# A change to a kernel

A Trainium2 kernel in raw Bass. Each change is traced through the code before it is run; then its result is given, and at the end why.

## The inputs

From the reference program:

~~~python
kernel_name = 'mk_gnn_preln_d1_gnn_r8_a7d820'
~~~

The reference program's inputs, by name, type and shape:

~~~text
x: float32 [18750, 64]
src: int32 [318750]
dst: int32 [318750]
edge_weight1: float32 [318750, 1]
L0_gnn_nbW0: float32 [64, 64]
L0_gnn_nbb0: float32 [64]
L0_gnn_selfW0: float32 [64, 64]
L0_gnn_selfb0: float32 [64]
L0_gnn_attW0: float32 [128, 1]
L0_gnn_attb0: float32 [1]
L0_gnn_nbW1: float32 [64, 64]
L0_gnn_nbb1: float32 [64]
L0_gnn_selfW1: float32 [64, 64]
L0_gnn_selfb1: float32 [64]
L0_gnn_attW1: float32 [128, 1]
L0_gnn_attb1: float32 [1]
~~~

## The kernel

This version passes the check below. Parts that the changes do not touch are left out, as marked.

~~~python
import concourse.bass as bass
from concourse import mybir
from contextlib import ExitStack
N, D, E = 18750, 64, 318750
P = 128
HI = -(-N // P)
NP = P * HI
CH = 8
SE = CH * P
RJ = 3
RP = -(-E // (SE * RJ))
NS = RP * RJ
NC = NS * CH
RW = RJ * SE
EP = NS * SE
PAD_ROW = NP
TABLE_ROWS = NP + P
GAMMA, ZETA = -0.45, 1.05
EPS_NOISE, EPS_DEG, EPS_LN = 1e-7, 1e-6, 1e-5
PIECES = 7
PH = HI // PIECES
PW = PH * D
# ... lines 23 to 29 stand in the diff
    row_d = nc.dram_tensor("row_d", (EP,), u16).ap()
# ... lines 31 to 37 stand in the diff
    tab_d = [[nc.dram_tensor(f"tab_d{L}_{k}", (TABLE_ROWS, D), f32).ap() for k in range(CH)] for L in range(2)]
    ctx = ExitStack()
    with ctx:
        def sb(name, shape, dt):
            return ctx.enter_context(nc.sbuf_tensor(name, shape, dt))
        def sem(name):
            return ctx.enter_context(nc.semaphore(name))
        cur = sb("cur", [P, HI * D], f32)
        work = sb("work", [P, HI * D], f32)
        rowf = sb("rowf", [P, NC], f32)
# ... lines 48 to 50 left out
        coli = sb("coli", [P, NC], i32)
        logit = sb("logit", [P, NC], f32)
        ga = sb("ga", [P, NC], f32)
        gb = sb("gb", [P, NC], f32)
        ones_lo = sb("ones_lo", [P, 2, SE], bf16)
        lo_bc = sb("lo_bc", [P, 2, SE], u16)
        row_bc = sb("row_bc", [P, 2, SE], u16)
# ... lines 58 to 64 stand in the diff
        trash = sb("trash", [P, 1], f32)
        ident = sb("ident", [P, P], f32)
        earlier = sb("earlier", [P, P], f32)
        W = [sb(f"W{L}", [D, 2 * D], f32) for L in range(2)]
        bias = [sb(f"bias{L}", [P, 1], f32) for L in range(2)]
        att = [sb(f"att{L}", [P, 2], f32) for L in range(2)]
        attb = [sb(f"attb{L}", [P, 1], f32) for L in range(2)]
        ab = sb("ab", [P, HI, 2], f32)
        abs3 = sb("abs3", [P, 3, 2, HI], bf16)
        abr = sb("abr", [P, 2, HI], f32)
# ... lines 75 to 98 stand in the diff
        B = [cur[0:RP, i * RW:(i + 1) * RW] for i in range(3)]
        U = [t[0:RP, 0:RW // 2].bitcast(u16) for t in (logit, ga, gb, rowf)]
        OB = [t[:, 0:2 * CH * HI].rearrange("p (h k n) -> p h k n", h=2, k=CH) for t in Y]
        OAw = [t[:, 2400:2400 + 2 * SE].rearrange("p (h k n) -> p h k n", h=2, k=CH) for t in Y]
        OA = [t[:, 4480:4480 + SE].bitcast(bf16).rearrange("p (h k n) -> p h k n", h=2, k=CH) for t in Y]
        s_pad, s_const, s_w, s_x = sem("s_pad"), sem("s_const"), sem("s_w"), sem("s_x")
        s_row, s_col, s_nz = sem("s_row"), sem("s_col"), sem("s_nz")
        s_u16, s_scr = sem("s_u16"), sem("s_scr")
# ... lines 107 to 113 stand in the diff
        s_oh = [sem("s_oh_r"), sem("s_oh_c")]
        s_g = [sem("s_g_r"), sem("s_g_c")]
        s_sel = [sem("s_sel_r"), sem("s_sel_c")]
        s_ob = sem("s_ob")
        s_oab, s_acm, s_R = sem("s_oab"), sem("s_acm"), sem("s_R")
        s_y, s_yd = sem("s_y"), sem("s_yd")
        s_oaw = sem("s_oaw")
        s_span, s_wide, s_local, s_basd, s_bases, s_bt, s_btd = (sem(n) for n in ("s_span", "s_wide", "s_local", "s_basd", "s_bases", "s_bt", "s_btd"))
        s_rl, s_cb, s_bw, s_cb2, s_yw = ([sem(f"{n}{h}") for h in range(2)] for n in ("s_rl", "s_cb", "s_bw", "s_cb2", "s_yw"))
        s_oc, s_ge, s_gev = sem("s_oc"), sem("s_ge"), sem("s_gev")
        s_zero = [sem("s_zero0"), sem("s_zero1")]
        s_rb = [sem("s_rb0"), sem("s_rb1")]
# ... lines 126 to 133 stand in the diff
        def steps(eng, n, body):
            body(0)
            with eng.Fori(1, n - 1) as i:
                body(i)
            body(n - 1)
        def rows_dma(eng, dram, tile, width, total, semaphore):
            full = total // width
            cut = full // 16 * 16
            for a, b in ((0, cut), (cut, full)):
# ... lines 143 to 151 stand in the diff
        def _(sp):
            sp.wait_ge(s_pad, 1)
            rows_dma(sp, src, A[0].bitcast(i32), RW, E, s_row)
            sp.wait_ge(s_pad, 2)
            rows_dma(sp, dst, A[1].bitcast(i32), RW, E, s_col)
            sp.wait_ge(s_pad, 3)
            rows_dma(sp, noise.rearrange("e o -> (e o)"), A[2], RW, E, s_nz)
            for L, (nbW, nbb, selfW, selfb, attW, attbias) in enumerate(params):
                sp.dma_start(W[L][:, 0:D], nbW).then_inc(s_w, 16)
                sp.dma_start(W[L][:, D:2 * D], selfW).then_inc(s_w, 16)
                sp.dma_start(bias[L][0:D, :], nbb.rearrange("(d o) -> d o", o=1)).then_inc(s_w, 16)
# ... lines 163 to 177 left out
            sp.dma_start(acc_d, cur[:, :]).then_inc(s_accd, 16)
# ... lines 179 to 181 left out
            is_local = sp.value_load(local[0:1, 0:1], min_val=0, max_val=1)
            def window(t):
                return sp.value_load(bases[0:1, bass.ds(t, 1)], min_val=0, max_val=NP - P)
            def spread(d, t):
                return d[bass.ds(t * SE, SE)].rearrange("(o f) -> o f", o=1).to_broadcast([P, SE])
# ... lines 187 to 193 stand in the diff
                        wait(sp, s_oh[t], base + i)
                        sp.dma_start(lo_bc[:, t, :], d[bass.ds(i * SE, SE)].rearrange("(o f) -> o f", o=1).to_broadcast([P, SE])).then_inc(s_lo[t], 16)
                def load_lo_local(i):
                    for h in range(2):
                        t = i * 2 + h
                        wait(sp, s_oh[0], base + t - 1)
                        sp.dma_start(lo_bc[:, h, :], spread(rlo_d, t)).then_inc(s_rl[h], 16)
# ... lines 201 to 207 stand in the diff
                    steps(sp, NS, load_lo)
                sp.wait_ge(s_y, L + 1)
                sp.dma_start(y_d[L].rearrange("(p f) d -> p (f d)", p=P), Y[L][:, :]).then_inc(s_yd, 16)
                def load_row(i):
                    for h in range(2):
                        wait(sp, s_sw, base + i * 2 + h - 1)
                        sp.dma_start(row_bc[:, h, :], row_d[bass.ds((i * 2 + h) * SE, SE)].rearrange("(o f) -> o f", o=1).to_broadcast([P, SE])).then_inc(s_rb[h], 16)
                def load_row_local(i):
                    for h in range(2):
                        t = i * 2 + h
                        wait(sp, s_sw, base + t - 1)
                        sp.dma_start(row_bc[:, h, :], spread(row_d, t)).then_inc(s_rb[h], 16)
                        wait(sp, s_oc, base + t - 1)
                        sp.dma_start(lo_bc[:, h, :], spread(crel_d, t)).then_inc(s_cb2[h], 16)
                        wait(sp, s_ge, base + t - 1)
                        sp.dma_start(yw[:, h, :], y_d[L][bass.ds(window(t), P), :]).then_inc(s_yw[h], 16)
                sp.wait_ge(s_yd, 16 * (L + 1))
                with sp.If(is_local):
                    steps(sp, NS // 2, load_row_local)
                with sp.Else():
                    steps(sp, NS // 2, load_row)
# ... lines 229 to 258 stand in the diff
            pool.iota(pid[:, :], [[0, 1]], base=0, channel_multiplier=1, allow_small_or_imprecise_dtypes=True).then_inc(s_const, 1)
            pool.iota(trash[:, :], [[0, 1]], base=NP, channel_multiplier=1, allow_small_or_imprecise_dtypes=True).then_inc(s_const, 1)
            pool.memset(ident[:, :], 0.0).then_inc(s_const, 1)
            pool.memset(earlier[:, :], 1.0).then_inc(s_const, 1)
            pool.memset(zero[:, :], 0.0).then_inc(s_const, 1)
# ... lines 264 to 270 left out
            pool.wait_ge(s_span, 2)
            pool.partition_all_reduce(wide[:, 1:2], wide[:, 0:1], P, bass.bass_isa.ReduceOp.max).then_inc(s_wide, 1)
            pool.wait_ge(s_local, 1)
            is_local = pool.value_load(local[0:1, 0:1], min_val=0, max_val=1)
            for L in range(2):
# ... lines 276 to 297 stand in the diff
                        for k in range(CH):
# ... lines 299 to 309 stand in the diff
        def _(act):
            def clear_tables(L):
                for k in range(CH):
                    t = tab_d[L][k].rearrange("(p r) d -> p (r d)", p=P)
# ... lines 314 to 354 stand in the diff
                def weigh(i):
                    for h in range(2):
                        t = i * 2 + h
                        act.wait_ge(s_oab, base + t + 1)
                        wait(act, s_acm, base + t - 1)
                        for k in range(CH):
                            act.activation(OAw[L][:, h, k, :], OA[L][:, h, k, :], ACT.Copy,
                                           scale=ga[:, bass.ds(t * CH + k, 1)]).then_inc(s_oaw, 1)
# ... lines 363 to 389 stand in the diff
            def link(ins):
                chained[0] += 1
                ins.then_inc(s_dve, 1)
                dve.wait_ge(s_dve, chained[0])
            dve.memset(A[0].bitcast(i32), PAD_ROW).then_inc(s_pad, 1)
            dve.memset(A[1].bitcast(i32), N - 1).then_inc(s_pad, 1)
            dve.memset(A[2], 0.5).then_inc(s_pad, 1)
            dve.memset(att[0][:, :], 0.0)
            dve.memset(att[1][:, :], 0.0).then_inc(s_pad, 1)
# ... lines 399 to 428 left out
            for a, d in enumerate(dest):
                dv = d[:, :].rearrange("q (p j k) -> q j k p", j=RJ, k=CH)
# ... lines 431 to 441 left out
            dve.tensor_scalar(ga[:, :], gb[:, :], EPS_NOISE, 1.0 - EPS_NOISE, ALU.max, ALU.min).then_inc(s_v2a, 1)
# ... lines 443 to 447 left out
            is_local = dve.value_load(local[0:1, 0:1], min_val=0, max_val=1)
            link(dve.memset(cur[96:P, :], 0.0))
            dve.sem_inc(s_split, 3)
            dve.wait_ge(s_x, 48)
            dve.wait_ge(s_const, 10)
# ... lines 453 to 459 stand in the diff
                link(dve.tensor_tensor(piece(work), piece(cur), s1.unsqueeze(2).to_broadcast([P, PH, D]), ALU.subtract))
                link(dve.tensor_tensor(sq, piece(work), piece(work), ALU.mult))
                dve.tensor_reduce(s0, sq, AX.X, ALU.add).then_inc(s_v2a, 1)
# ... lines 463 to 496 stand in the diff
                    dve.tensor_scalar(ones_lo[:, t, :], lo_bc[:, t, :], pid[:, 0:1], None, ALU.is_equal).then_inc(s_oh[t], 1)
                def select(t, i):
                    dve.wait_ge(s_g[t], base + i + 1)
                    wait(dve, s_sel[t], base + i)
                    for k in range(CH):
                        c = i * CH + k
                        ins = dve.scalar_tensor_tensor(
# ... lines 504 to 506 left out
                    ins.then_inc(s_sel[t], 1)
# ... lines 508 to 513 left out
                def row_one_hot(i, h):
                    dve.wait_ge(s_rl[h], (base // 2 + i + 1) * 16)
                    wait(dve, s_g[0], base + i * 2 + h - 1)
                    dve.tensor_scalar(ones_lo[:, h, :], lo_bc[:, h, :], pid[:, 0:1], None, ALU.is_equal).then_inc(s_oh[0], 1)
                def gather_local(i, last=False):
                    for h in range(2):
                        t = i * 2 + h
                        if not (last and h == 1):
# ... lines 522 to 528 stand in the diff
                            c = t * CH + k
                            ins = dve.scalar_tensor_tensor(
                                junk[0][:, k, :], iota[:, :], hif[:, bass.ds(c, 1)],
# ... lines 532 to 537 stand in the diff
                    with dve.Fori(1, NS // 2 - 1) as i:
                        gather_local(i)
                    gather_local(NS // 2 - 1, True)
                with dve.Else():
                    one_hot(0, 0)
                    with dve.Fori(0, NS - 1) as i:
                        gather(i)
                    gather(NS - 1, True)
                dve.wait_ge(s_sel[0], base + NS)
                dve.wait_ge(s_sel[1], base + NS)
# ... lines 548 to 555 left out
                def scatter(i):
                    for h in range(2):
                        t = i * 2 + h
                        wait(dve, s_acm, base + t - 1)
                        dve.tensor_tensor(OA[L][:, h, :, :], iota[:, 0:P].unsqueeze(1).to_broadcast([P, CH, P]),
                                          lof[:, bass.ds(t * CH, CH)].unsqueeze(2).to_broadcast([P, CH, P]), ALU.is_equal).then_inc(s_oab, 1)
                        dve.tensor_tensor(OB[L][:, h, :, :], iota[:, :].unsqueeze(1).to_broadcast([P, CH, HI]),
                                          hif[:, bass.ds(t * CH, CH)].unsqueeze(2).to_broadcast([P, CH, HI]), ALU.is_equal).then_inc(s_ob, 1)
                steps(dve, NS // 2, scatter)
                dve.wait_ge(s_R, L + 1)
                dve.tensor_scalar(abr[:, 0, :], psR[:, 0, 0:HI], EPS_DEG, None, ALU.add).then_inc(s_v2a, 1)
                dve.wait_ge(s_a2v, 4 + PIECES + 2 * L)
                link(dve.reciprocal(abr[:, 1, :], dinv[:, :]))
                link(dve.tensor_scalar(dinv[:, :], abr[:, 1, :], 0.0, 10.0, ALU.max, ALU.min))
# ... lines 570 to 593 stand in the diff
                        for k in range(CH):
                            ins = dve.tensor_scalar(Sw[:, h, k, :], row_bc[:, h, k * P:(k + 1) * P], rowf[:, bass.ds(c + k, 1)],
# ... lines 596 to 631 stand in the diff
            n = 0
            pe.wait_ge(s_split, 1)
            for a in (B[0], A[0], B[1], A[1], A[2]):
                for j in range(RJ):
                    for kk in range(2):
                        if n >= 6:
                            pe.wait_ge(s_tpe, n - 5)
                        for k in range(4):
                            f = (j * CH + kk * 4 + k) * P
                            ins = pe.transpose(psG[:, n % 6, k * RP:(k + 1) * RP], a[:, f:f + P], ident[0:RP, 0:RP])
                        ins.then_inc(s_tp, 1)
                        n += 1
            pe.wait_ge(s_w, 16 * 14)
            pe.wait_ge(s_local, 1)
# ... lines 646 to 673 stand in the diff
                        pe.wait_ge(s_oh[t], base + i + 1)
                        wait(pe, s_sel[t], base + i)
                        for k in range(CH):
                            for m in range(3):
                                ins = pe.matmul(psG[:, 3 * t + k // 3, (k % 3) * HI:(k % 3 + 1) * HI],
                                                ones_lo[:, t, k * P:(k + 1) * P], abs3[:, m, t, :], start=m == 0, stop=m == 2)
                        ins.then_inc(s_g[t], 1)
                def gather_local(i):
                    for h in range(2):
                        t = i * 2 + h
                        pe.wait_ge(s_oh[0], base + t + 1)
                        wait(pe, s_sel[0], base + t - 1)
                        for k in range(CH):
                            for m in range(3):
                                ins = pe.matmul(psG[:, 3 * h + k // 3, (k % 3) * HI:(k % 3 + 1) * HI],
                                                ones_lo[:, h, k * P:(k + 1) * P], abs3[:, m, 0, :], start=m == 0, stop=m == 2)
                        ins.then_inc(s_g[0], 1)
                        pe.wait_ge(s_oh[1], base + t + 1)
# ... lines 692 to 698 stand in the diff
                with pe.Else():
                    steps(pe, NS, gather)
                pe.wait_ge(s_sel[1], base + NS)
                pe.matmul(psR[:, 0, 0:HI], zero[:, 0:P], zero[:, 0:HI], start=True, stop=False)
                def scatter(i):
                    for h in range(2):
                        t = i * 2 + h
                        pe.wait_ge(s_ob, base + t + 1)
                        for k in range(CH):
                            pe.wait_ge(s_oaw, (base + t) * CH + k + 1)
                            ins = pe.matmul(psR[:, 0, 0:HI], OAw[L][:, h, k, :], OB[L][:, h, k, :], start=False, stop=False)
# ... lines 710 to 712 left out
                def body(i, by_window):
                    for h in range(2):
                        t = i * 2 + h
                        if by_window:
                            pe.wait_ge(s_oc, base + t + 1)
                            pe.wait_ge(s_yw[h], (base // 2 + i + 1) * 16)
                            wait(pe, s_gev, base + t - 1)
                            for k in range(CH):
                                ins = pe.matmul(psG[:, 2 + h, k * D:(k + 1) * D], OC[:, h, k * P:(k + 1) * P], yw[:, h, :], start=True, stop=True)
                            ins.then_inc(s_ge, 1)
                            pe.wait_ge(s_gev, base + t + 1)
                        else:
                            pe.wait_ge(s_gat[h], (base // 2 + i + 1) * 16 * CH)
                        pe.wait_ge(s_sw, base + t + 1)
                        wait(pe, s_mo, base + t - 1)
                        for k in range(CH):
                            ins = pe.matmul(psG[:, h, k * D:(k + 1) * D], Sw[:, h, k, :], G[:, h, k, :], start=True, stop=True)
                        ins.then_inc(s_pm, 1)
# ... lines 731 to 751 left out
~~~

## The check

Each version is built for the chip and then run in the instruction-level simulator with its race detector on. The run must end, and the outputs must be finite and agree with the reference within bounds. A version can fail by a data race, a semaphore race, a deadlock, NaN or inf, wrong values, a read of memory that it has not written, or a refusal by the build. The simulator fills memory that was never written with NaN and refuses most reads of bytes that still belong to an earlier tile.

## Change 1, to the kernel above

~~~diff
--- before.py
+++ after.py
@@ -23,7 +23,8 @@
 ZW = TABLE_ROWS * D // P // 8
 GH = 3
 NG = HI // GH
-assert HI % PIECES == 0 and HI % GH == 0 and NG % 2 == 1 and NS % 2 == 0
+GP = PH // GH
+assert HI % PIECES == 0 and PH % GH == 0 and GP % 2 == 1 and NS % 4 == 0
 def build(nc, x, src, dst, noise, params, out):
     f32, bf16, i32, u16 = mybir.dt.float32, mybir.dt.bfloat16, mybir.dt.int32, mybir.dt.uint16
     ALU, ACT, AX = mybir.AluOpType, mybir.ActivationFunctionType, mybir.AxisListType
@@ -31,7 +32,7 @@
     rlo_d = nc.dram_tensor("rlo_d", (EP,), u16).ap()
     crel_d = nc.dram_tensor("crel_d", (EP,), u16).ap()
     base_d = nc.dram_tensor("base_d", (NS,), i32).ap()
-    b_d = [nc.dram_tensor(f"b_d{L}", (NP, 1), f32).ap() for L in range(2)]
+    b_d = [nc.dram_tensor(f"b_d{L}", (NP, 3), bf16).ap() for L in range(2)]
     clo_d = nc.dram_tensor("clo_d", (EP,), u16).ap()
     acc_d = nc.dram_tensor("acc_d", (P, HI * D), f32).ap()
     y_d = [nc.dram_tensor(f"y_d{L}", (NP, D), f32).ap() for L in range(2)]
@@ -58,7 +59,7 @@
         Z = sb("Z", [P, CH * (P + HI)], f32)
         G = sb("G", [P, 2, CH, D], f32)
         Sw = sb("Sw", [P, 2, CH, P], f32)
-        Mo = sb("Mo", [P, 2, CH, D], f32)
+        Mo = work[:, 0:4 * CH * D].rearrange("p (u k d) -> p u k d", u=4, k=CH)
         zero = sb("zero", [P, ZW], f32)
         iota = sb("iota", [P, HI], f32)
         pid = sb("pid", [P, 1], f32)
@@ -75,24 +76,27 @@
         st = sb("st", [P, 2, PH], f32)
         eps = sb("eps", [P, 2], f32)
         dinv = sb("dinv", [P, HI], f32)
-        ridx = sb("ridx", [P, 2, CH], i32)
+        ridx = sb("ridx", [P, 4, CH], i32)
         cidx = sb("cidx", [P, 2, CH], i32)
         cnt = sb("cnt", [P, CH], f32)
         dtmp = sb("dtmp", [P, CH], f32)
         psG = ctx.enter_context(nc.psum_tensor("psG", [P, 6, 512], f32))
         psR = ctx.enter_context(nc.psum_tensor("psR", [P, 2, 512], f32))
-        bt = sb("bt", [P, HI], f32)
-        bw = sb("bw", [P, 2], f32)
+        bt = sb("bt", [P, HI, 3], bf16)
+        bw = sb("bw", [P, 2, 4], bf16)
         yw = sb("yw", [P, 2, D], f32)
         bases = sb("bases", [1, NS], i32)
         span = sb("span", [P, 3, RJ], f32)
         wide = sb("wide", [P, 2], f32)
         local = sb("local", [P, 1], i32)
+        OCb = Z[:, 0:SE].bitcast(bf16).rearrange("p (h n) -> p h n", h=2)
         OC = Z[:, 0:2 * SE].rearrange("p (h n) -> p h n", h=2)
         junk = [t.rearrange("p (k n) -> p k n", k=CH) for t in
                 (Sw[:, :, :, :].rearrange("p a k n -> p (a k n)")[:, 0:CH * HI], Z[:, 0:CH * HI])]
-        junk2 = sb("junk2", [P, CH, P], f32)
+        junk2 = work[:, 4 * CH * D:4 * CH * D + SE].rearrange("p (k n) -> p k n", k=CH)
         Xs = Z[:, 1536:1536 + 2 * GH * D].rearrange("p (s n) -> p s n", s=2)
+        hT = [Z[0:D, s * GH * P:(s + 1) * GH * P] for s in range(2)]
+        rT = [Z[:, (2 + s) * GH * P:(3 + s) * GH * P] for s in range(2)]
         X = [work, cur]
         Y = [cur, work]
         A = [work[0:RP, i * RW:(i + 1) * RW] for i in range(3)]
@@ -107,7 +111,7 @@
         s_split, s_tp, s_tpe = sem("s_split"), sem("s_tp"), sem("s_tpe")
         s_dve, s_v2a, s_a2v = sem("s_dve"), sem("s_v2a"), sem("s_a2v")
         s_acc, s_accd = sem("s_acc"), sem("s_accd")
-        s_stg = sem("s_stg")
+        s_stg, s_xp = sem("s_stg"), sem("s_xp")
         s_T, s_hT, s_mm, s_rT, s_sm, s_ab = (sem(n) for n in ("s_T", "s_hT", "s_mm", "s_rT", "s_sm", "s_ab"))
         s_abs, s_mask = sem("s_abs"), sem("s_mask")
         s_lo = [sem("s_lo_r"), sem("s_lo_c")]
@@ -126,8 +130,12 @@
         s_cnt, s_idx, s_sw, s_pm, s_mo = (sem(n) for n in ("s_cnt", "s_idx", "s_sw", "s_pm", "s_mo"))
         s_gat = [sem("s_gat0"), sem("s_gat1")]
         s_tab = [sem(f"s_tab{k}") for k in range(CH)]
-        s_tl = [sem("s_tl0"), sem("s_tl1")]
-        s_add, s_piece, s_outd = sem("s_add"), sem("s_piece"), [sem("s_outd0"), sem("s_outd1")]
+        s_tl = [sem(f"s_tl{k}") for k in range(4)]
+        s_accl, s_fin = sem("s_accl"), sem("s_fin")
+        s_add, s_piece, s_outd = sem("s_add"), sem("s_piece"), sem("s_outd")
+        slots = [tuple(range(u, min(u + 2, GP))) for u in range(0, GP, 2)]
+        def lag(u):
+            return 1 if u == 0 else 2
         def wait(eng, semaphore, value):
             if not isinstance(value, int) or value > 0:
                 eng.wait_ge(semaphore, value)
@@ -143,9 +151,6 @@
                 eng.dma_start(tile[a:b, 0:width], dram[a * width:b * width].rearrange("(p f) -> p f", f=width)).then_inc(semaphore, 16)
             rest = total - full * width
             eng.dma_start(tile[full:full + 1, 0:rest], dram[full * width:total].rearrange("(p f) -> p f", p=1)).then_inc(semaphore, 16)
-        def stored(i):
-            tail = (N - N // HI * HI) * D
-            return 16 * sum(2 + (j * PW < tail) for j in range(i % 2, i + 1, 2))
         xv = x.rearrange("n d -> (n d)")
         block = ctx.enter_context(nc.Block())
         @block.sync
@@ -187,7 +192,7 @@
             for L in range(2):
                 base = L * NS
                 sp.wait_ge(s_bt, L + 1)
-                sp.dma_start(b_d[L].rearrange("(p f) o -> p (f o)", p=P), bt[:, :]).then_inc(s_btd, 16)
+                sp.dma_start(b_d[L].rearrange("(p f) o -> p (f o)", p=P), bt[:, :, :].rearrange("p f o -> p (f o)")).then_inc(s_btd, 16)
                 sp.wait_ge(s_btd, 16 * (L + 1))
                 def load_lo(i):
                     for t, d in enumerate((rlo_d, clo_d)):
@@ -201,7 +206,7 @@
                         wait(sp, s_oh[1], base + t - 1)
                         sp.dma_start(row_bc[:, h, :], spread(crel_d, t)).then_inc(s_cb[h], 16)
                         wait(sp, s_g[1], base + t - 1)
-                        sp.dma_start(bw[:, h:h + 1], b_d[L][bass.ds(window(t), P), :]).then_inc(s_bw[h], 16)
+                        sp.dma_start(bw[:, h, 0:3], b_d[L][bass.ds(window(t), P), :]).then_inc(s_bw[h], 16)
                 with sp.If(is_local):
                     steps(sp, NS // 2, load_lo_local)
                 with sp.Else():
@@ -229,30 +234,15 @@
                 for k in range(CH):
                     sp.wait_ge(s_tab[k], 16 * NS * (L + 1))
                 sp.wait_ge(s_yd, 16 * (L + 1))
-                srcs = [tab_d[L][k][0:NP, :].rearrange("(p f) d -> p (f d)", p=P) for k in range(CH)] + [acc_d] * L
-                before = 0 if L == 0 else PIECES * CH
-                for i in range(PIECES):
-                    for k, s_ in enumerate(srcs):
-                        n = before + i * len(srcs) + k
-                        if n >= before + 2:
-                            sp.wait_ge(s_add, n - 1)
-                        sp.dma_start(work[:, (n % 2) * PW:(n % 2 + 1) * PW], s_[:, i * PW:(i + 1) * PW]).then_inc(s_tl[n % 2], 16)
+                def load_piece(i):
+                    for k in range(CH):
+                        wait(sp, s_add, (L * PIECES + i) * CH + k - 3)
+                        t = tab_d[L][k][0:NP, :].rearrange("(p f) d -> p (f d)", p=P)
+                        sp.dma_start(work[:, (k % 4) * PW:(k % 4 + 1) * PW], t[:, bass.ds(i * PW, PW)]).then_inc(s_tl[k % 4], 16)
                     if L == 1:
-                        sp.wait_ge(s_piece, i + 1)
-                        o = work[:, (2 + i % 2) * PW:(3 + i % 2) * PW]
-                        a, b = i * PW, (i + 1) * PW
-                        full = N // HI
-                        tail = (N - full * HI) * D
-                        ov = out.rearrange("n d -> (n d)")
-                        main = ov[0:full * HI * D].rearrange("(p f) -> p f", f=HI * D)
-                        cut = full // 16 * 16
-                        sp.dma_start(main[0:cut, a:b], o[0:cut, :]).then_inc(s_outd[i % 2], 16)
-                        sp.dma_start(main[cut:full, a:b], o[cut:full, :]).then_inc(s_outd[i % 2], 16)
-                        w = min(b, tail) - a
-                        if w > 0:
-                            sp.dma_start(ov[full * HI * D + a:full * HI * D + a + w].rearrange("(o f) -> o f", o=1), o[full:full + 1, 0:w]).then_inc(s_outd[i % 2], 16)
-            for i in (PIECES - 2, PIECES - 1):
-                sp.wait_ge(s_outd[i % 2], stored(i))
+                        wait(sp, s_piece, i)
+                        sp.dma_start(work[:, 5 * PW:6 * PW], acc_d[:, bass.ds(i * PW, PW)]).then_inc(s_accl, 16)
+                steps(sp, PIECES, load_piece)
         @block.gpsimd
         def _(pool):
             pool.iota(iota[:, :], [[1, HI]], base=0, channel_multiplier=0, allow_small_or_imprecise_dtypes=True).then_inc(s_const, 1)
@@ -276,22 +266,22 @@
                 base = L * NS
                 pool.wait_ge(s_yd, 16 * (L + 1))
                 pool.wait_ge(s_zero[L], 16 * CH * 8)
-                def add_messages(i, h):
-                    t = i * 2 + h
+                def add_messages(t, u):
                     pool.wait_ge(s_mo, base + t + 1)
                     for k in range(CH):
                         wait(pool, s_tab[k], (base + t) * 16)
                         pool.nop(nofuse=True)
                         pool.indirect_dma_start(
-                            out=tab_d[L][k], out_offset=bass.IndirectOffsetOnAxis(ap=ridx[:, h, k:k + 1], axis=0),
-                            in_=Mo[:, h, k, :], in_offset=None, compute_op=ALU.add).then_inc(s_tab[k], 16)
+                            out=tab_d[L][k], out_offset=bass.IndirectOffsetOnAxis(ap=ridx[:, u, k:k + 1], axis=0),
+                            in_=Mo[:, u, k, :], in_offset=None, compute_op=ALU.add).then_inc(s_tab[k], 16)
                 def body_local(i):
-                    for h in range(2):
-                        pool.wait_ge(s_idx, base + i * 2 + h + 1)
-                        add_messages(i, h)
+                    for u in range(4):
+                        pool.wait_ge(s_idx, base + i * 4 + u + 1)
+                        add_messages(i * 4 + u, u)
                 def body(i):
-                    for h in range(2):
-                        t = i * 2 + h
+                    for u in range(4):
+                        h = u % 2
+                        t = i * 4 + u
                         pool.wait_ge(s_idx, base + t + 1)
                         wait(pool, s_pm, base + t - 1)
                         pool.nop(nofuse=True)
@@ -299,11 +289,11 @@
                             pool.indirect_dma_start(
                                 out=G[:, h, k, :], out_offset=None, in_=y_d[L],
                                 in_offset=bass.IndirectOffsetOnAxis(ap=cidx[:, h, k:k + 1], axis=0)).then_inc(s_gat[h], 16)
-                        add_messages(i, h)
+                        add_messages(t, u)
                 with pool.If(is_local):
-                    steps(pool, NS // 2, body_local)
+                    steps(pool, NS // 4, body_local)
                 with pool.Else():
-                    steps(pool, NS // 2, body)
+                    steps(pool, NS // 4, body)
             for k in range(CH):
                 pool.wait_ge(s_tab[k], 16 * NS * 2)
         @block.scalar
@@ -314,41 +304,44 @@
                     for i in range(8):
                         act.dma_start(t[:, i * ZW:(i + 1) * ZW], zero[:, :]).then_inc(s_zero[L], 16)
             act.wait_ge(s_const, 8)
-            clear_tables(0)
             act.wait_ge(s_v2a, 1)
             act.activation(logit[:, :], ga[:, :], ACT.Ln).then_inc(s_a2v, 1)
             act.activation(gb[:, :], ga[:, :], ACT.Ln, bias=1.0, scale=-1.0).then_inc(s_a2v, 1)
-            for p_ in range(PIECES):
+            clear_tables(0)
+            def deviations(p_):
                 act.wait_ge(s_v2a, 2 + p_)
                 act.activation(st[:, 1, :], st[:, 0, :], ACT.Sqrt, bias=eps[:, 0:1], scale=1.0 / D).then_inc(s_a2v, 1)
+            deviations(0)
             act.wait_ge(s_w, 16 * 14)
             act.wait_ge(s_local, 1)
             is_local = act.value_load(local[0:1, 0:1], min_val=0, max_val=1)
             for L in range(2):
                 base = L * NS
-                def node_group(g, slot):
-                    n = L * NG + g
-                    hT = Z[0:D, slot * 384:(slot + 1) * 384]
-                    rT = Z[:, 768 + slot * 384:768 + (slot + 1) * 384]
-                    act.wait_ge(s_T, n + 1)
-                    act.activation(hT, psG[0:D, slot, 0:384], ACT.Copy).then_inc(s_hT, 1)
-                    act.wait_ge(s_mm, n + 1)
-                    wait(act, s_sm, n - 1)
-                    act.activation(rT, psG[:, 2 + slot, 0:384], ACT.Relu, bias=bias[L][:, 0:1]).then_inc(s_rT, 1)
-                def pair(i):
-                    for s in range(2):
-                        node_group(i * 2 + s, s)
-                steps(act, NG // 2, pair)
-                node_group(NG - 1, 0)
-                def col_values(i):
-                    for h in range(2):
-                        t = i * 2 + h
-                        act.wait_ge(s_g[1], base + t + 1)
-                        act.activation(gb[:, bass.ds(t * CH, CH)], psR[:, h, 0:CH], ACT.Copy).then_inc(s_sel[1], 1)
-                with act.If(is_local):
-                    steps(act, NS // 2, col_values)
-                with act.Else():
-                    act.nop()
+                def node_piece(p_):
+                    if L == 0 and (not isinstance(p_, int) or p_ + 1 < PIECES):
+                        deviations(p_ + 1)
+                    act.wait_ge(s_xp, L * PIECES + p_ + 1)
+                    for us in slots:
+                        for u in us:
+                            g = p_ * GP + u
+                            wait(act, s_T, L * NG + g + 1 - lag(u))
+                            act.activation(Xs[:, u % 2, :], X[L][:, bass.ds(g * (GH * D), GH * D)], ACT.Copy).then_inc(s_stg, 1)
+                        for u in us:
+                            act.wait_ge(s_T, L * NG + p_ * GP + u + 1)
+                            act.activation(hT[u % 2], psG[0:D, u % 2, 0:GH * P], ACT.Copy).then_inc(s_hT, 1)
+                        for u in us:
+                            n = L * NG + p_ * GP + u
+                            act.wait_ge(s_mm, n + 1)
+                            wait(act, s_sm, n + 1 - lag(u))
+                            act.activation(rT[u % 2], psG[:, 2 + u % 2, 0:GH * P], ACT.Relu, bias=bias[L][:, 0:1]).then_inc(s_rT, 1)
+                        for u in us:
+                            g = p_ * GP + u
+                            act.wait_ge(s_sm, L * NG + g + 1)
+                            act.activation(ab[:, bass.ds(g * GH, GH), :].rearrange("p h t -> p (h t)"),
+                                           psG[:, 4 + u % 2, 0:2 * GH], ACT.Copy).then_inc(s_ab, 1)
+                steps(act, PIECES, node_piece)
+                if L == 0:
+                    clear_tables(1)
                 act.wait_ge(s_v2a, 2 + PIECES + 2 * L)
                 act.activation(gb[:, :], ga[:, :], ACT.Sigmoid).then_inc(s_a2v, 1)
                 act.wait_ge(s_mask, L + 1)
@@ -363,27 +356,37 @@
                 steps(act, NS // 2, weigh)
                 act.wait_ge(s_v2a, 3 + PIECES + 2 * L)
                 act.activation(dinv[:, :], abr[:, 0, :], ACT.Sqrt).then_inc(s_a2v, 1)
-                if L == 0:
-                    clear_tables(1)
-                def messages(i, h):
-                    t = i * 2 + h
+                def messages(t, u):
                     act.wait_ge(s_pm, base + t + 1)
                     for k in range(CH):
-                        wait(act, s_tab[k], (base + t - 1) * 16)
-                    act.activation(Mo[:, h, :, :].rearrange("p k d -> p (k d)"), psG[:, h, :], ACT.Copy).then_inc(s_mo, 1)
+                        wait(act, s_tab[k], (base + t - 3) * 16)
+                    act.activation(Mo[:, u, :, :].rearrange("p k d -> p (k d)"), psG[:, u % 2, :], ACT.Copy).then_inc(s_mo, 1)
                 def body(i):
-                    for h in range(2):
-                        messages(i, h)
+                    for u in range(4):
+                        messages(i * 4 + u, u)
                 def body_local(i):
-                    for h in range(2):
-                        act.wait_ge(s_ge, base + i * 2 + h + 1)
-                        wait(act, s_pm, base + i * 2 + h - 1)
+                    for u in range(4):
+                        t, h = i * 4 + u, u % 2
+                        act.wait_ge(s_ge, base + t + 1)
+                        wait(act, s_pm, base + t - 1)
                         act.activation(G[:, h, :, :].rearrange("p k d -> p (k d)"), psG[:, 2 + h, :], ACT.Copy).then_inc(s_gev, 1)
-                        messages(i, h)
+                        messages(t, u)
                 with act.If(is_local):
-                    steps(act, NS // 2, body_local)
+                    steps(act, NS // 4, body_local)
                 with act.Else():
-                    steps(act, NS // 2, body)
+                    steps(act, NS // 4, body)
+            full = N // HI
+            cut = full // 16 * 16
+            flat = out.rearrange("n d -> (n d)")
+            main = flat[0:full * HI * D].rearrange("(p f) -> p f", f=HI * D)
+            def store_piece(i):
+                act.wait_ge(s_piece, i + 1)
+                for a, b in ((0, cut), (cut, full)):
+                    act.dma_start(main[a:b, bass.ds(i * PW, PW)], cur[a:b, bass.ds(i * PW, PW)]).then_inc(s_outd, 16)
+            steps(act, PIECES, store_piece)
+            tail = (N - full * HI) * D
+            act.dma_start(flat[full * HI * D:N * D].rearrange("(p f) -> p f", p=1), cur[full:full + 1, 0:tail]).then_inc(s_outd, 16)
+            act.wait_ge(s_outd, 16 * (2 * PIECES + 1))
         @block.vector
         def _(dve):
             chained = [0]
@@ -453,7 +456,7 @@
             for p_ in range(PIECES):
                 def piece(t):
                     return t[:, p_ * PW:(p_ + 1) * PW].rearrange("p (h d) -> p h d", d=D)
-                sq = Z[:, 0:PW].rearrange("p (h d) -> p h d", d=D)
+                sq = Sw[:, :, :, :].rearrange("p a k n -> p (a k n)")[:, 0:PW].rearrange("p (h d) -> p h d", d=D)
                 s0, s1 = st[:, 0, :], st[:, 1, :]
                 link(dve.tensor_reduce(s0, piece(cur), AX.X, ALU.add))
                 link(dve.tensor_scalar(s1, s0, 1.0 / D, None, ALU.mult))
@@ -463,34 +466,21 @@
                 dve.wait_ge(s_a2v, 3 + p_)
                 link(dve.reciprocal(s0, s1))
                 link(dve.tensor_tensor(piece(work), piece(work), s0.unsqueeze(2).to_broadcast([P, PH, D]), ALU.mult))
-                link(dve.tensor_scalar(piece(work), piece(work), 0.0, None, ALU.max))
+                dve.tensor_scalar(piece(work), piece(work), 0.0, None, ALU.max).then_inc(s_xp, 1)
+                dve.wait_ge(s_xp, p_ + 1)
                 link(dve.tensor_tensor(piece(cur), piece(cur), piece(work), ALU.add))
             dve.sem_inc(s_acc, 1)
             for L in range(2):
                 base = L * NS
-                def stage(g, slot):
-                    wait(dve, s_T, L * NG + g - 1)
-                    dve.tensor_copy(Xs[:, slot, :], X[L][:, bass.ds(g * (GH * D), GH * D)]).then_inc(s_stg, 1)
-                def node_group(g, slot):
-                    n = L * NG + g
-                    dve.wait_ge(s_sm, n + 1)
-                    dve.tensor_copy(ab[:, bass.ds(g * GH, GH), :], psG[:, 4 + slot, 0:2 * GH].rearrange("p (h t) -> p h t", t=2)).then_inc(s_ab, 1)
-                def pair(i):
-                    for s in range(2):
-                        stage(i * 2 + s, s)
-                    for s in range(2):
-                        node_group(i * 2 + s, s)
-                steps(dve, NG // 2, pair)
-                stage(NG - 1, 0)
-                node_group(NG - 1, 0)
                 dve.wait_ge(s_ab, NG * (L + 1))
-                dve.tensor_copy(bt[:, :], ab[:, :, 1]).then_inc(s_bt, 1)
                 abv = ab[:, :, :].rearrange("p h t -> p t h")
                 link(dve.tensor_copy(abs3[:, 0, :, :], abv))
                 link(dve.tensor_tensor(abr[:, :, :], abv, abs3[:, 0, :, :], ALU.subtract))
                 link(dve.tensor_copy(abs3[:, 1, :, :], abr[:, :, :]))
                 link(dve.tensor_tensor(abr[:, :, :], abr[:, :, :], abs3[:, 1, :, :], ALU.subtract))
                 dve.tensor_copy(abs3[:, 2, :, :], abr[:, :, :]).then_inc(s_abs, 1)
+                dve.wait_ge(s_abs, L + 1)
+                dve.tensor_copy(bt[:, :, :], abs3[:, :, 1, :].rearrange("p m h -> p h m")).then_inc(s_bt, 1)
                 def one_hot(t, i):
                     dve.wait_ge(s_lo[t], (base + i + 1) * 16)
                     wait(dve, s_g[t], base + i)
@@ -522,7 +512,7 @@
                             row_one_hot(i + h, 1 - h)
                         dve.wait_ge(s_cb[h], (base // 2 + i + 1) * 16)
                         wait(dve, s_g[1], base + t - 1)
-                        dve.tensor_scalar(OC[:, h, :], row_bc[:, h, :], pid[:, 0:1], None, ALU.is_equal).then_inc(s_oh[1], 1)
+                        dve.tensor_scalar(OCb[:, h, :], row_bc[:, h, :], pid[:, 0:1], None, ALU.is_equal).then_inc(s_oh[1], 1)
                         dve.wait_ge(s_g[0], base + t + 1)
                         wait(dve, s_sel[0], base + t)
                         for k in range(CH):
@@ -532,6 +522,9 @@
                                 psG[:, 3 * h + k // 3, (k % 3) * HI:(k % 3 + 1) * HI], ALU.is_equal, ALU.mult,
                                 accum_out=ga[:, bass.ds(c, 1)])
                         ins.then_inc(s_sel[0], 1)
+                        dve.wait_ge(s_g[1], base + t + 1)
+                        dve.tensor_reduce(gb[:, bass.ds(t * CH, CH)], psR[:, h, 0:3 * CH].rearrange("p (k m) -> p k m", m=3),
+                                          AX.X, ALU.add).then_inc(s_sel[1], 1)
                 with dve.If(is_local):
                     row_one_hot(0, 0)
                     gather_local(0)
@@ -570,24 +563,25 @@
                 dve.tensor_tensor(Y[L][:, :].rearrange("p (h d) -> p h d", d=D), X[L][:, :].rearrange("p (h d) -> p h d", d=D),
                                   dinv[:, :].unsqueeze(2).to_broadcast([P, HI, D]), ALU.mult).then_inc(s_y, 1)
                 def body(i, by_window):
-                    for h in range(2):
-                        t = i * 2 + h
+                    for u in range(4):
+                        t, h = i * 4 + u, u % 2
                         c = t * CH
                         wait(dve, s_idx, base + t)
-                        dve.wait_ge(s_rb[h], ((base // 2) + i + 1) * 16)
+                        dve.wait_ge(s_rb[h], (base // 2 + i * 2 + u // 2 + 1) * 16)
                         for k in range(CH):
                             dve.scalar_tensor_tensor(junk2[:, k, :], row_bc[:, h, k * P:(k + 1) * P], rowf[:, bass.ds(c + k, 1)],
                                                      earlier[:, :], ALU.is_equal, ALU.mult, accum_out=cnt[:, k:k + 1])
                         for k in range(CH):
-                            wait(dve, s_tab[k], (base + t - 1) * 16)
+                            wait(dve, s_tab[k], (base + t - 3) * 16)
+                        wait(dve, s_pm, base + t - 1)
                         dve.tensor_copy(cidx[:, h, :], coli[:, bass.ds(c, CH)])
                         dve.tensor_scalar(dtmp[:, :], rowf[:, bass.ds(c, CH)], -1.0, trash[:, 0:1], ALU.mult, ALU.add).then_inc(s_cnt, 1)
                         dve.wait_ge(s_cnt, (base + t) * 2 + 1)
                         dve.scalar_tensor_tensor(dtmp[:, :], cnt[:, :], 1.0, dtmp[:, :], ALU.min, ALU.mult).then_inc(s_cnt, 1)
                         dve.wait_ge(s_cnt, (base + t) * 2 + 2)
-                        dve.tensor_tensor(ridx[:, h, :], dtmp[:, :], rowf[:, bass.ds(c, CH)], ALU.add).then_inc(s_idx, 1)
+                        dve.tensor_tensor(ridx[:, u, :], dtmp[:, :], rowf[:, bass.ds(c, CH)], ALU.add).then_inc(s_idx, 1)
                         if by_window:
-                            dve.wait_ge(s_cb2[h], (base // 2 + i + 1) * 16)
+                            dve.wait_ge(s_cb2[h], (base // 2 + i * 2 + u // 2 + 1) * 16)
                             wait(dve, s_ge, base + t - 1)
                             dve.tensor_scalar(OC[:, h, :], lo_bc[:, h, :], pid[:, 0:1], None, ALU.is_equal).then_inc(s_oc, 1)
                         wait(dve, s_pm, base + t - 1)
@@ -596,36 +590,36 @@
                                                     ga[:, bass.ds(c + k, 1)], ALU.is_equal, ALU.mult)
                         ins.then_inc(s_sw, 1)
                 with dve.If(is_local):
-                    steps(dve, NS // 2, lambda i: body(i, True))
+                    steps(dve, NS // 4, lambda i: body(i, True))
                 with dve.Else():
-                    steps(dve, NS // 2, lambda i: body(i, False))
-                parts = CH + L
-                before = 0 if L == 0 else PIECES * CH
-                for p_ in range(PIECES):
-                    S = work[:, (2 + p_ % 2) * PW:(3 + p_ % 2) * PW]
-                    if L == 1 and p_ >= 2:
-                        dve.wait_ge(s_outd[p_ % 2], stored(p_ - 2))
-                    for k in range(parts):
-                        n = before + p_ * parts + k
-                        dve.wait_ge(s_tl[n % 2], 16 * (n // 2 + 1))
-                        T = work[:, (n % 2) * PW:(n % 2 + 1) * PW]
+                    steps(dve, NS // 4, lambda i: body(i, False))
+                def combine(i):
+                    S = work[:, 4 * PW:5 * PW]
+                    C = cur[:, bass.ds(i * PW, PW)]
+                    dv = dinv[:, bass.ds(i * PH, PH)].unsqueeze(2).to_broadcast([P, PH, D])
+                    def by_node(t):
+                        return t.rearrange("p (h d) -> p h d", d=D)
+                    for k in range(CH):
+                        n = (L * PIECES + i) * CH + k
+                        dve.wait_ge(s_tl[k % 4], 16 * ((L * PIECES + i) * 2 + k // 4 + 1))
+                        T = work[:, (k % 4) * PW:(k % 4 + 1) * PW]
                         if k == 0:
-                            ins = dve.tensor_copy(S, T)
+                            wait(dve, s_xp, L * PIECES + i + PIECES)
+                            dve.tensor_copy(S, T).then_inc(s_add, 1)
                         else:
-                            ins = dve.tensor_tensor(S, S, T, ALU.add)
-                        ins.then_inc(s_add, 1)
+                            dve.tensor_tensor(S, S, T, ALU.add).then_inc(s_add, 1)
                         dve.wait_ge(s_add, n + 1)
-                        if k == CH - 1:
-                            Sv = S.rearrange("p (h d) -> p h d", d=D)
-                            dv = dinv[:, p_ * PH:(p_ + 1) * PH].unsqueeze(2).to_broadcast([P, PH, D])
-                            C = cur[:, p_ * PW:(p_ + 1) * PW]
-                            if L == 0:
-                                link(dve.tensor_tensor(C.rearrange("p (h d) -> p h d", d=D), Sv, dv, ALU.mult))
-                            else:
-                                link(dve.tensor_tensor(Sv, Sv, dv, ALU.mult))
-                                link(dve.tensor_tensor(S, S, C, ALU.add))
-                    if L == 1:
-                        dve.sem_inc(s_piece, 1)
+                    if L == 0:
+                        dve.tensor_tensor(by_node(C), by_node(S), dv, ALU.mult).then_inc(s_xp, 1)
+                    else:
+                        dve.tensor_tensor(by_node(S), by_node(S), dv, ALU.mult).then_inc(s_fin, 1)
+                        dve.wait_ge(s_accl, 16 * (i + 1))
+                        dve.wait_ge(s_fin, i * 2 + 1)
+                        dve.tensor_tensor(S, S, C, ALU.add).then_inc(s_fin, 1)
+                        dve.wait_ge(s_fin, i * 2 + 2)
+                        dve.tensor_tensor(C, S, work[:, 5 * PW:6 * PW], ALU.add).then_inc(s_piece, 1)
+                        dve.wait_ge(s_piece, i + 1)
+                steps(dve, PIECES, combine)
         @block.tensor
         def _(pe):
             pe.wait_ge(s_const, 10)
@@ -646,28 +640,28 @@
             is_local = pe.value_load(local[0:1, 0:1], min_val=0, max_val=1)
             for L in range(2):
                 base = L * NS
-                def pair(i, slots=2):
-                    for s in range(slots):
-                        g = i * 2 + s
-                        pe.wait_ge(s_stg, L * NG + g + 1)
-                        for b in range(GH):
-                            ins = pe.transpose(psG[0:D, s, b * P:(b + 1) * P], Xs[:, s, b * D:(b + 1) * D], ident[:, :])
-                        ins.then_inc(s_T, 1)
-                    for s in range(slots):
-                        n = L * NG + i * 2 + s
-                        pe.wait_ge(s_hT, n + 1)
-                        wait(pe, s_rT, n - 1)
-                        pe.matmul(psG[:, 2 + s, 0:384], W[L][:, :], Z[0:D, s * 384:(s + 1) * 384], start=True, stop=True).then_inc(s_mm, 1)
-                    for s in range(slots):
-                        n = L * NG + i * 2 + s
-                        pe.wait_ge(s_rT, n + 1)
-                        wait(pe, s_ab, n - 1)
-                        rT = Z[:, 768 + s * 384:768 + (s + 1) * 384]
-                        for b in range(GH):
-                            ins = pe.matmul(psG[:, 4 + s, 2 * b:2 * b + 2], rT[:, b * P:(b + 1) * P], att[L][:, :], start=True, stop=True)
-                        ins.then_inc(s_sm, 1)
-                steps(pe, NG // 2, pair)
-                pair(NG // 2, 1)
+                def node_piece(p_):
+                    for us in slots:
+                        for u in us:
+                            pe.wait_ge(s_stg, L * NG + p_ * GP + u + 1)
+                            pe.nop(nofuse=True)
+                            for b in range(GH):
+                                ins = pe.transpose(psG[0:D, u % 2, b * P:(b + 1) * P], Xs[:, u % 2, b * D:(b + 1) * D], ident[:, :])
+                            ins.then_inc(s_T, 1)
+                        for u in us:
+                            n = L * NG + p_ * GP + u
+                            pe.wait_ge(s_hT, n + 1)
+                            wait(pe, s_rT, n + 1 - lag(u))
+                            pe.matmul(psG[:, 2 + u % 2, 0:GH * P], W[L][:, :], hT[u % 2], start=True, stop=True).then_inc(s_mm, 1)
+                        for u in us:
+                            n = L * NG + p_ * GP + u
+                            pe.wait_ge(s_rT, n + 1)
+                            wait(pe, s_ab, n + 1 - lag(u))
+                            for b in range(GH):
+                                ins = pe.matmul(psG[:, 4 + u % 2, 2 * b:2 * b + 2], rT[u % 2][:, b * P:(b + 1) * P], att[L][:, :], start=True, stop=True)
+                            ins.then_inc(s_sm, 1)
+                pe.wait_ge(s_tpe, 5 * RJ * 2)
+                steps(pe, PIECES, node_piece)
                 pe.wait_ge(s_abs, L + 1)
                 def gather(i):
                     for t in range(2):
@@ -692,7 +686,7 @@
                         pe.wait_ge(s_bw[h], (base // 2 + i + 1) * 16)
                         wait(pe, s_sel[1], base + t - 1)
                         for k in range(CH):
-                            ins = pe.matmul(psR[:, h, k:k + 1], OC[:, h, k * P:(k + 1) * P], bw[:, h:h + 1], start=True, stop=True)
+                            ins = pe.matmul(psR[:, h, 3 * k:3 * k + 3], OCb[:, h, k * P:(k + 1) * P], bw[:, h, 0:3], start=True, stop=True)
                         ins.then_inc(s_g[1], 1)
                 with pe.If(is_local):
                     steps(pe, NS // 2, gather_local)
~~~

### Trace

1. The hunks, in order.
   - Constants: GP and the asserts.
   - `b_d` and `bt` become three bf16 terms, and `bw` is widened.
   - `Mo` and `junk2` move into `work`; `ridx` gets four slots.
   - `OCb`, `hT` and `rT` are views of Z.
   - `s_xp`, four `s_tl`, `s_accl` and `s_fin` appear; `s_outd` becomes one semaphore; `stored` goes.
   - sync: `bt` store, `bw` load, and `load_piece` as a runtime loop.
   - gpsimd: four message slots.
   - scalar: `node_piece` does staging and `ab` evacuation, `clear_tables` moves, `messages` has four slots, and the output stores move here.
   - vector: `sq` moves to Sw, LN increments `s_xp`, staging is removed, the column gather ends in a `tensor_reduce`, `body` has four slots, and `combine` is a loop.
   - tensor: `node_piece`, plus the three-column window matmul.

2. Constants. HI = 147, PH = 21, PW = 1344, NG = 49, GP = 7, NS = 3·104 = 312. The asserts hold: 21 % 3 = 0, 7 is odd, 312 % 4 = 0. `slots` is (0,1),(2,3),(4,5),(6,). `work` has 9408 columns: Mo takes 0:2048, junk2 2048:3072, and the combine buffers reach 6·1344 = 8064. All fit, and SBUF use falls because Mo and junk2 lose their own space.

3. Does `node_piece` reuse a slot too early? Slot 0 is used by u = 6 and then by u = 0 of the next piece, and lag(0) = 1 makes act wait for `s_T` ≥ g, so group g−1 is transposed. For u = 2, lag 2 gives `s_T` ≥ g−1, which covers group g−2. On PE, `s_rT` ≥ n+1−lag(u) and `s_ab` ≥ n+1−lag(u) protect banks 2/3 and 4/5 the same way. Banks 0/1 are rewritten only after the next `s_stg`, which act issues behind the earlier hT copy; the Trainium skill gives ScalarE a strict FIFO queue. The startup transposes are closed by `pe.wait_ge(s_tpe, 5 * RJ * 2)`.

4. Can act and DVE lock up in LN? node_piece(0) first runs deviations(1), needing `s_v2a` ≥ 3. DVE reaches that in piece 1 without any node result, since it waits only for `s_a2v` and its own `s_xp`. At p_ = 6 the integer test skips deviations(7). No cycle here. `sq` in Sw no longer collides with act's Z views.

5. Column gather. OCb is written by DVE after `s_ab` ≥ 49(L+1), hence after PE read hT and rT. `bw[:, h, 0:3]` is filled by the DMA before PE's `s_bw` wait, and both matmul operands are bf16. psR bank h is rewritten only after `wait(pe, s_sel[1], base + t - 1)`, which covers the `tensor_reduce` of t−2. The reduce follows `s_g[1]` ≥ base+t+1. Columns 3k..3k+2 end at 24. `bt` is fed from abs3 after `s_abs` is waited for.

6. Mo and junk2 in `work`, layer 1, where Y[1] is `work`: could they overwrite Y before its store finishes? SP issues `load_row` only after `s_yd` ≥ 32; DVE's first junk2 write waits for `s_rb`, and act's first Mo write follows `s_pm`, `s_sw` and so that wait. In layer 0 the Y product reads `work` earlier on DVE, and its `s_y` reaches both through SP's store, the `s_yd` wait and the same `s_rb` wait. Slot reuse: at t = 4 act waits for `s_tab` ≥ 16·(base+1), i.e. message 0 landed; ridx has the same wait. That holds at t = 311 too (309 counts, covering 307).

7. Loads of combine. SP waits for all `s_tab` and `s_yd` before touching `work`, so Mo reads and junk2 writes are over. For n = 4, `s_add` ≥ 1 means the add of n = 0 finished before slot 0 is refilled. DVE's wait for slot 0 is 16·1 at k = 0 and 16·2 at k = 4 in piece 0; with only one DMA per slot in flight these counts are exact. The accumulator buffer at 6720:8064 is refilled only after `s_piece` ≥ i.

8. Does the guard on S in `combine` hold in both layers? The line is `wait(dve, s_xp, L * PIECES + i + PIECES)` at k = 0. The increments of `s_xp`, a name new in this diff, are two: the LN `dve.tensor_scalar(piece(work), ...).then_inc(s_xp, 1)`, run 7 times in all, and `dve.tensor_tensor(by_node(C), by_node(S), dv, ALU.mult).then_inc(s_xp, 1)` under `if L == 0`, run 7 times.
   - L = 0, i = 0: needs 7, present from LN.
   - L = 0, i = 3: needs 10; pieces 0 to 2 gave 3 more.
   - L = 0, i = 6: needs 13, present. After it the value is 14.
   - L = 1, i = 0: needs 7 + 0 + 7 = 14, present.
   - L = 1, i = 1: needs 15.

9. Who could bring `s_xp` to 15? In the L = 1 branch the three products increment `s_fin`, `s_fin` and `s_piece`; none touches `s_xp`. Act only waits for `s_xp`, at most 7+6+1 = 14. The semaphore is new here, so unchanged hidden lines cannot increment it. `steps(dve, PIECES, combine)` does reach i = 1, in the Fori from 1 to 6, where `wait` emits the wait since the value is not a Python integer.

10. Consequence. DVE stops at layer 1, piece 1, k = 0. SP fills four slots and stalls on `s_add`; act stores piece 0 and stalls on `s_piece` ≥ 2. Nothing else can advance.

11. Other new accesses briefly. Output stores read cur pieces after `s_piece`; piece i of C is written once in layer 1. `clear_tables(1)` writes tab_d[1], which the pool guards by `s_zero[1]`. The tail store is issued after the loop, when all pieces would be done.

12. Weighing. The orderings checked in steps 3 to 7 hold, and the values that reach the output were never shown wrong. The wait for 15 on a semaphore that ends at 14 is certain on every schedule and independent of the local or general branch. The forecast is that the run hangs in the second layer's combine loop.

Verdict before the run: it deadlocks (chance of passing: 3 in 100).

### Result

The version deadlocked.

~~~text
DeadlockException: Deadlock detected!
simulate(): machine quiescent with 6 timeline(s) still parked — deadlock:
  The program has branches, so an instruction said to be still to come may never run.
  Core 0: DVE is stuck at I-9994 (TensorCopy, kernel.py:608): s_xp (Sem118) is 14 and must be >= 15. Everything found on this core that adds to it has run; DVE I-7897 (TensorTensor, kernel.py:613) is the last in program order.
  Core 0: ACT is stuck at I-12652 (FusedRegOps, just before kernel.py:385): s_piece (Sem188) is 1 and must be >= 2. DVE I-10066 (TensorTensor, kernel.py:620) would add 1, but comes 30 instructions after I-9994, where DVE is stuck; 1 more instruction would add to it.
  Core 0: SP is stuck at I-950 (DMACopy, kernel.py:241): s_add (Sem187) is 64 and must be >= 65. DVE I-9994 (TensorCopy, kernel.py:608) would add 1, but DVE is stuck at it; 15 more instructions would add to it.
  Core 0: PE is stuck at I-12473 (EventSemaphore, just after kernel.py:723): barrier_Pool_Activation_PE_DVE_SP_release (Sem97) is 0 and must be >= 1. PL I-12480 (EventSemaphore) would add 4, but comes 1 instruction after I-12479, where PL is stuck.
  Core 0: PL is stuck at I-12479 (EventSemaphore): barrier_Pool_Activation_PE_DVE_SP_gather (Sem96) is 1 and must be >= 4. ACT I-12470 (Drain, just after kernel.py:388) would add 1, but comes 10 instructions after I-12652, where ACT is stuck; 2 more instructions would add to it.
~~~

## Trying a fix

Steps 8 to 10 found it: DVE needs `s_xp` 15 at the TensorCopy, while the message shows 14. A repair must end the `s_xp` count at `2 * PIECES` in layer 1, where the closing `dve.wait_ge(s_piece, i + 1)` already protects S.

~~~diff
--- before.py
+++ after.py
@@ -605,5 +605,5 @@
                         T = work[:, (k % 4) * PW:(k % 4 + 1) * PW]
                         if k == 0:
-                            wait(dve, s_xp, L * PIECES + i + PIECES)
+                            wait(dve, s_xp, PIECES + i if L == 0 else 2 * PIECES)
                             dve.tensor_copy(S, T).then_inc(s_add, 1)
                         else:
~~~

Layer 0 keeps its counts 7 to 13. Layer 1 waits for 14, which layer 0 supplies, and each later piece copies into S only after `s_piece` counted the last addition of the piece before, which follows every read of S. The counts of `s_fin`, `s_accl`, `s_tl` and the 15 output stores agree. Pieces 1 to 6 and the tail store have not yet run, so a race or wrong value there could still show. Chance of passing: 87 in 100.

The patched version passed the check.

The patched version passed, which confirms the repair in the simulator; it was not run on a chip. The patch cures the fault. In layer 1 the wait for 14 is already met at piece 0, and later pieces rest on the closing `s_piece` wait. Nothing of the change is given up. The "must" before the patch is too strong: an increment of `s_xp` at the end of each layer 1 piece, after its closing `s_piece` wait, would also feed the growing wait. The forecast's "Pieces 1 to 6" had not run in layer 1 only; layer 0 had run them. No other printed wait shows the slip.

## Why change 1 failed

A wait must have enough increments on the path that the program takes; the rule comes from the code's arithmetic and the deadlock report. Before the change, `link` ordered the reuse of `S` in layer 0, and `dve.wait_ge(s_outd[p_ % 2], stored(p_ - 2))` ordered it in layer 1. A chip would hang too, since the Trainium skill's page on debugging hangs lists unsatisfiable semaphore waits as a cause (chip not run).

The trace in hindsight. The forecast was right. Steps 8 and 9 decided it, by counting every increment of `s_xp` per layer against the wait, and step 10's stall points match the message.

Step 6 is false in "309 counts, covering 307": at t = 311 the wait is 311 − 3 = 308 messages, covering 0 to 307. Step 9 is false in "the three products": layer 1 has one product and two adds, though the semaphores named are right. Step 4 is incomplete in "it waits only for": `link` also waits for `s_dve`, but DVE raises that itself, so the conclusion stands. Step 3 rests banks 0/1 on queue order, while PE's own `pe.wait_ge(s_hT, n + 1)` before the matmul already puts the hT copy before the next transpose into that bank. Step 7's "the add of n = 0" is the `dve.tensor_copy(S, T)` that increments `s_add`; the ordering is as stated.

The failing run settles the hang and that layer 1's piece 0 completed. The patched version's pass settles, for the simulator, the doubts closed in steps 3 to 7. No deciding step rested on left-out lines.

To carry over. When one loop body serves two layers and its wait counts across both, tally the semaphore's increments branch by branch, up to the last trip of the last layer. An increment under `if L == 0` cannot feed a wait that goes on growing in layer 1.
